# A change to a kernel

A Trainium2 kernel in raw Bass. Each change is traced through the code before it is run; then its result is given, and at the end why.

## The inputs

From the reference program:

~~~python
kernel_name = 'mk_audio_tower_d2_tok_aud1d256_r4_918fa2'
~~~

The reference program's inputs, by name, type and shape:

~~~text
x: float32 [128, 8192]
L0_tok_w1: float32 [16, 2, 3]
L0_tok_b1: float32 [16]
L0_tok_g1: float32 [16]
L0_tok_be1: float32 [16]
L0_tok_m1: float32 [16]
L0_tok_v1: float32 [16]
L0_tok_w2: float32 [64, 16, 3]
L0_tok_b2: float32 [64]
L0_tok_g2: float32 [64]
L0_tok_be2: float32 [64]
L0_tok_m2: float32 [64]
L0_tok_v2: float32 [64]
L0_tok_wq: float32 [8, 64]
L0_tok_bq: float32 [8]
L0_tok_wk: float32 [8, 64]
L0_tok_bk: float32 [8]
L0_tok_wv: float32 [64, 64]
L0_tok_bv: float32 [64]
L0_tok_gamma: float32 []
L0_tok_w3: float32 [128, 64, 4]
L0_tok_b3: float32 [128]
L0_tok_g3: float32 [128]
L0_tok_be3: float32 [128]
L0_tok_m3: float32 [128]
L0_tok_v3: float32 [128]
L0_attn_wqv_w: float32 [1536, 64]
L0_attn_wqv_b: float32 [1536]
L0_attn_wk: float32 [8, 64]
L0_attn_fanin_w: float32 [64, 64]
L0_attn_fanin_b: float32 [64]
L0_ffn_route_id: int32 [64]
L0_ffn_Wi: float32 [128, 64]
L0_ffn_bi: float32 [128]
L0_ffn_Wr: float32 [2, 16, 128, 128]
L0_ffn_br: float32 [2, 16, 128]
L0_ffn_Ws: float32 [2, 1, 128, 128]
L0_ffn_bs: float32 [2, 1, 128]
L0_ffn_Wo: float32 [64, 128]
L0_ffn_bo: float32 [64]
L1_attn_Wq: float32 [64, 512]
L1_attn_bq: float32 [512]
L1_attn_Wk: float32 [64, 512]
L1_attn_bk: float32 [512]
L1_attn_Wv: float32 [64, 512]
L1_attn_bv: float32 [512]
L1_attn_Wu: float32 [512, 64]
L1_attn_bu: float32 [64]
L1_ffn_router_w: float32 [8, 64]
L1_ffn_w1: float32 [8, 64, 64]
L1_ffn_b1: float32 [8, 64]
L1_ffn_w2: float32 [8, 64, 64]
L1_ffn_b2: float32 [8, 64]
~~~

## The kernel

This version passes the check below. Parts that the changes do not touch are left out, as marked.

~~~python
from collections import namedtuple
from contextlib import ExitStack
import concourse.bass as bass
from concourse import mybir
F32 = mybir.dt.float32
I32 = mybir.dt.int32
ALU = mybir.AluOpType
ACT = mybir.ActivationFunctionType
AX = mybir.AxisListType
P = 128
SAMPLES = 128
PAIRS = SAMPLES // 2
TOK = 128
D = 64
HEADS = 8
HID = 128
LAYERS = 2
ROUTES = 16
EXPERTS = 8
GROUP = 8
GROUPS = SAMPLES // GROUP
GP = GROUP // 2
# ... lines 23 to 30 left out
class Part:
    def __init__(self, nc, ctx, name):
        self.nc, self.ctx, self.name, self.mine = nc, ctx, name, []
    def sb(self, name, shape, dt=F32):
        return self.ctx.enter_context(self.nc.sbuf_tensor(f"{self.name}_{name}", shape, dt))
    def sem(self, name):
        s = self.ctx.enter_context(self.nc.semaphore(f"{self.name}_{name}"))
        self.mine.append(s)
        return s
    def sems(self, names):
        return named(**{n: self.sem(n) for n in names.split()})
# ... lines 42 to 47 left out
def spread(ap, axis, size):
    a = ap.unsqueeze(axis)
    shape = list(a.shape)
    shape[axis] = size
    return a.broadcast_to(shape)
def layer_norm_start(dve, nc, n, src, b, s):
    nc.vector.tensor_reduce(b.sum[:], src, AX.X, ALU.add).then_inc(s.ln_sum, 1)
    dve.wait_ge(s.ln_sum, n + 1)
    nc.vector.scalar_tensor_tensor(out=b.xc[:], in0=spread(b.sum[:], 2, D), scalar=-1.0 / D, in1=src,
                                   op0=ALU.mult, op1=ALU.add).then_inc(s.ln_centred, 1)
    dve.wait_ge(s.ln_centred, n + 1)
    nc.vector.tensor_tensor(b.sq[:], b.xc[:], b.xc[:], ALU.mult).then_inc(s.ln_squared, 1)
    dve.wait_ge(s.ln_squared, n + 1)
    nc.vector.tensor_reduce(b.var[:], b.sq[:], AX.X, ALU.add).then_inc(s.ln_sumsq, 1)
    dve.wait_ge(s.ln_sumsq, n + 1)
    nc.vector.tensor_scalar(b.var[:], b.var[:], 1.0 / D, EPS, ALU.mult, ALU.add).then_inc(s.ln_var, 1)
def layer_norm_end(dve, nc, n, b, s):
    dve.wait_ge(s.ln_root, n + 1)
    nc.vector.tensor_tensor(b.xn[:], b.xc[:], spread(b.rstd[:], 2, D), ALU.mult).then_inc(s.ln_done, 1)
def layer_norm_root(pool, nc, n, b, s):
    pool.wait_ge(s.ln_var, n + 1)
    nc.gpsimd.tensor_tensor(b.rstd[:], b.var[:], b.minus_half[:], ALU.pow).then_inc(s.ln_root, 1)
LN_SEMS = "ln_sum ln_centred ln_squared ln_sumsq ln_var ln_root ln_done half_set "
def layer_norm_buffers(part, ns):
    return named(sum=part.sb("ln_sum", [P, ns]), var=part.sb("ln_var", [P, ns]),
                           rstd=part.sb("ln_rstd", [P, ns]), minus_half=part.sb("ln_minus_half", [P, ns]),
                           xc=part.sb("ln_xc", [P, ns, D]), sq=part.sb("ln_sq", [P, ns, D]),
                           xn=part.sb("ln_xn", [P, ns, D]))
def tokenise(nc, A, h, PS):
    with ExitStack() as ctx:
# ... lines 78 to 83 left out
        wv = p.sb("wv", [P, P])
        bqk = p.sb("bqk", [40, 2])
        bv = p.sb("bv", [P, P])
        gamma = p.sb("gamma", [P, 1])
        ident = p.sb("ident", [P, P])
        cols = p.sb("cols", [P, 5, 3])
# ... lines 90 to 94 left out
        warm = p.sb("warm", [P, 1])
# ... lines 96 to 105 left out
        nmax = p.sb("nmax", [P, 2 * GP])
# ... lines 107 to 121 left out
        with nc.Block() as block:
            @block.sync
            def _(sp):
# ... lines 125 to 127 left out
                with sp.Fori(0, TURNS) as i:
                    for j in range(2):
                        n = 2 * i + j
                        sp.wait_ge(x_used[j], i)
                        rows = A.x_rows[bass.ds(n * 16, 16), :]
# ... lines 133 to 202 left out
            def _(act):
# ... lines 204 to 206 left out
                with act.Fori(0, TURNS) as i:
                    for j in range(2):
# ... lines 209 to 219 left out
                        nc.scalar.activation(q[:].rearrange("p a b -> p (a b)"), PS[0:40, 4, :], ACT.Identity,
                                             bias=bqk[:, 0:1]).then_inc(s.q, 1)
# ... lines 222 to 310 left out
    return bass.AP(tensor=a.tensor, offset=a.offset, ap=[[pstep, pn], [TOK + 2, HH], [ROWS, KEYS], [1, 2]])
def l1_attention(nc, A, h, PS):
    with ExitStack() as ctx:
        p = Part(nc, ctx, "l1")
        wq = p.sb("wq", [P, HEADS, P])
        wv = p.sb("wv", [P, 2 * HEADS * D])
        bv = p.sb("bv", [P, 2 * HEADS * D])
        fan = p.sb("fan", [P, P])
        fan_b = p.sb("fan_b", [P, P])
        ident = p.sb("ident", [P, P])
# ... lines 321 to 328 left out
        warm = p.sb("warm", [P, 1])
        ln = layer_norm_buffers(p, 2)
        xT = p.sb("xT", [P, 2, TOK])
        nxT = p.sb("nxT", [P, 2, TOK])
        xpad = p.sb("xpad", [P, 2, 2, TOK])
# ... lines 334 to 353 left out
        o_psum = [p.sem(f"o_psum{m}") for m in range(2)]
# ... lines 355 to 363 left out
        def run(eng, steps):
            steps(None, (0, 0, 0), (1, 1, 0))
            with eng.Fori(0, PAIRS // 2 - 1) as i:
                steps((2 * i, 0, i), (2 * i + 1, 1, i), (2 * i + 2, 0, i + 1))
                steps((2 * i + 1, 1, i), (2 * i + 2, 0, i + 1), (2 * i + 3, 1, i + 1))
            k = PAIRS // 2 - 1
            steps((2 * k, 0, k), (2 * k + 1, 1, k), None)
            steps((2 * k + 1, 1, k), None, None)
        with nc.Block() as block:
# ... lines 373 to 386 left out
            def _(dve):
                dve.wait_ge(s.weights, 16 * len(loads))
                dve.wait_ge(s.zeroed, 3)
                step = 0
# ... lines 391 to 414 left out
                for b in range(2):
                    rows = slice(64 * b, 64 * b + 64)
# ... lines 417 to 423 left out
                def normalise_1(n):
                    hp = h[:, bass.ds(n * 2, 2), :]
                    layer_norm_start(dve, nc, n, hp, ln, s)
                def normalise_2(n):
# ... lines 428 to 430 left out
                    hp = h[:, bass.ds(n * 2, 2), :]
# ... lines 432 to 483 left out
                def add_up(n):
# ... lines 485 to 487 left out
                    hp = h[:, bass.ds(n * 2, 2), :]
                    nc.vector.tensor_tensor(hp, hp, z[:].rearrange("p (b w) -> p b w", b=2), ALU.add)\
                        .then_inc(s.added, 1)
                def step(at, prev, this, nxt):
                    g, m = at // QUADS, at % QUADS
                    if prev and at == 1:
                        take_logits(*prev, KGROUPS - 2)
                    if prev and at == 5:
                        take_logits(*prev, KGROUPS - 1)
                    if this and at >= 9 and m == 1:
                        take_logits(*this, g - 2)
                    if this and at == 1:
                        take_xterm(this[0], this[1])
                    if this and at == 3:
                        take_v(this[0], this[1], 0)
                    if this and at == 6:
                        take_v(this[0], this[1], 1)
                    if nxt and at == 4:
                        normalise_1(nxt[0])
                    if nxt and at == 8:
                        normalise_2(nxt[0])
                    if prev and at == 11:
                        take_eT(prev[0], 0)
                    if prev and at == 16:
                        take_eT(prev[0], 1)
                    if prev and at == 22:
                        gate(*prev)
                    if prev and at == 25:
                        add_up(prev[0])
                    if nxt and at == 27:
                        take_x(nxt[0], nxt[1])
                    if nxt and at == 29:
                        take_q(nxt[0], nxt[1])
                    if this:
                        n, j, _ = this
                        mine = [c for c in range(4) if 4 * m + c in VECTOR_TILES]
                        dve.wait_ge(used[m], n * KGROUPS + g)
                        for c in mine:
                            key = g * KEYS + 4 * c + m
                            nc.vector.tensor_scalar(tiles[:, 4 * m + c, :], qs[:, j, :], xT[:, j, key:key + 1], 0.0,
                                                    ALU.subtract, ALU.max).then_inc(s.tile_vector, 1)
# ... lines 529 to 536 left out
            def _(act):
# ... lines 538 to 558 left out
                def step(at, prev, this, nxt):
                    g, m = at // QUADS, at % QUADS
                    if prev and at in (0, 4, 8):
                        exponentials(*prev, KGROUPS - 3 + g)
                    if this and at >= 12 and m == 0:
                        exponentials(*this, g - 3)
                    if prev and at in (14, 19):
                        take_a(prev[0], prev[1], (at - 14) // 5)
                    if prev and at == 21:
                        gate_exp(*prev)
                    if nxt and at == 31:
                        take_qterm(nxt[0], nxt[1])
                    if this:
                        n, j, _ = this
                        if at == 0:
                            act.wait_ge(s.x, n + 1)
                            act.wait_ge(s.q, n + 1)
                        mine = [c for c in range(4) if 4 * m + c in SCALAR_TILES]
                        act.wait_ge(used[m], n * KGROUPS + g)
                        for c in mine:
                            key = g * KEYS + 4 * c + m
                            nc.scalar.activation(tiles[:, 4 * m + c, :], qs[:, j, :], ACT.Relu,
                                                 bias=nxT[:, j, key:key + 1]).then_inc(s.tile_scalar, 1)
# ... lines 582 to 584 left out
            def _(pe):
# ... lines 586 to 662 left out
                def attend(n, j):
# ... lines 664 to 674 left out
                    mm.then_inc(o_psum[j], 1)
# ... lines 676 to 678 left out
                def step(at, prev, this, nxt):
                    g, m = at // QUADS, at % QUADS
                    if prev and at == 3:
                        transpose_logits(*prev, KGROUPS - 1)
                    if this and at >= 7 and m == 3:
                        transpose_logits(*this, g - 1)
                    if this and at == 1:
                        make_v(this[0], this[1], 1)
                    if prev and at in (6, 11):
                        transpose_e(prev[0], prev[1], (at - 6) // 5)
                    if prev and at in (9, 14):
                        transpose_back(prev[0], (at - 9) // 5)
                    if prev and at == 16:
                        attend(prev[0], prev[1])
                    if prev and at == 20:
                        fan_in(prev[0])
                    if nxt and at == 22:
                        if not prev:
                            pe.wait_ge(s.v, 2 * this[0] + 2)
                        make_x(nxt[0])
                    if nxt and at == 24:
                        if prev:
                            pe.wait_ge(s.z, prev[0] + 1)
                        make_q(nxt[0], nxt[1])
                    if nxt and at == 26:
                        make_qterm(nxt[0], nxt[1])
                    if nxt and at == 28:
                        make_xterm(nxt[0], nxt[1])
                    if nxt and at == 30:
                        make_v(nxt[0], nxt[1], 0)
                    if this:
                        quad(this[0], g, m)
# ... lines 711 to 717 left out
def routed_layers(nc, A, h, PS):
    with ExitStack() as ctx:
# ... lines 720 to 726 left out
        ident = p.sb("ident", [P, P])
# ... lines 728 to 732 left out
        warm = p.sb("warm", [P, 1])
        ln = layer_norm_buffers(p, GROUP)
        xT = p.sb("xT", [P, GP, TOK])
        hid = p.sb("hid", [P, LAYERS + 1, GP, 2, TOK])
        own = p.sb("own", [P, LAYERS, GP, HID + 1])
        res = p.sb("res", [P, GROUP, D])
        s = p.sems(LN_SEMS + "weights ids ones shared residual route_steps route warm xT_psum xT h0_psum "
                   "h0 own o_psum o added")
        hl_psum = [p.sem(f"layer_psum{m}") for m in range(LAYERS)]
        hl = [p.sem(f"layer{m}") for m in range(LAYERS)]
        loads = [(wi[:], A.rt_wi), (wr[:, :, 0:ROUTES, :], A.rt_wr), (ws[:], A.rt_ws), (wo[:], A.rt_wo),
                 (bi[:], A.rt_bi), (bo[:], A.rt_bo), (ident[:], A.ident), (ids[:], A.route_id)]
        with nc.Block() as block:
            @block.sync
            def _(sp):
                for dst, src in loads:
                    sp.dma_start(dst, src).then_inc(s.weights, 16)
            @block.gpsimd
            def _(pool):
                nc.gpsimd.memset(ln.minus_half[:], -0.5).then_inc(s.half_set, 1)
# ... lines 753 to 755 left out
                with pool.Fori(0, GROUPS) as n:
# ... lines 757 to 759 left out
                    for g in range(GP):
                        r = pool.value_load(route[0:1, bass.ds(n * GP + g, 1)], min_val=0, max_val=ROUTES)
                        last = nc.gpsimd.tensor_copy(own[:, :, g, :], wr[:, :, bass.ds(r, 1), :].rearrange(
                            "p l o c -> p (l o) c"))
                        last.then_inc(s.own, 1)
            @block.vector
            def _(dve):
                dve.wait_ge(s.weights, 16 * len(loads))
# ... lines 768 to 778 left out
                nc.vector.tensor_tensor(m1[:], m1[:], m2[:], ALU.mult).then_inc(s.route_steps, 1)
                nc.vector.tensor_scalar(idf[:], idf[:], -float(ROUTES), None, ALU.add).then_inc(s.route_steps, 1)
                dve.wait_ge(s.route_steps, 5)
                nc.vector.tensor_tensor(idf[:], idf[:], m1[:], ALU.mult).then_inc(s.route_steps, 1)
                dve.wait_ge(s.route_steps, 6)
                nc.vector.tensor_scalar(route[:], idf[:], float(ROUTES), None, ALU.add).then_inc(s.route, 1)
                with dve.Fori(0, GROUPS) as n:
                    hg = h[:, bass.ds(n * GROUP, GROUP), :]
                    layer_norm_start(dve, nc, n, hg, ln, s)
                    layer_norm_end(dve, nc, n, ln, s)
                    dve.wait_ge(s.xT_psum, n + 1)
                    nc.vector.tensor_copy(xT[:].rearrange("p a b -> p (a b)"), PS[:, 0, :]).then_inc(s.xT, 1)
                    dve.wait_ge(s.o_psum, n + 1)
                    nc.vector.tensor_tensor(res[:], PS[:, 7, :].rearrange("p (a b) -> p a b", a=GROUP),
                                            spread(bo[:], 1, GROUP), ALU.add).then_inc(s.o, 1)
                    dve.wait_ge(s.o, n + 1)
                    nc.vector.tensor_tensor(hg, hg, res[:], ALU.add).then_inc(s.added, 1)
            @block.scalar
            def _(act):
                act.wait_ge(s.weights, 16 * len(loads))
                nc.scalar.activation(warm[:], bi[:], ACT.Relu).then_inc(s.warm, 1)
                with act.Fori(0, GROUPS) as n:
                    act.wait_ge(s.h0_psum, n + 1)
                    for b in range(2):
                        nc.scalar.activation(hid[:, 0, :, b, :], PS[:, 1 + b, :].rearrange("p (g t) -> p g t", g=GP),
                                             ACT.Relu, bias=bi[:]).then_inc(s.h0, 1)
                    for l in range(LAYERS):
                        for g in range(GP):
                            act.wait_ge(hl_psum[l], GP * n + g // 2 * 2 + 2)
                            nc.scalar.activation(hid[:, l + 1, g], PS[:, 3 + 2 * l + g // 2, (g % 2) * 256:(g % 2) * 256 + 256]
                                                 .rearrange("p (b t) -> p b t", b=2), ACT.Relu,
                                                 bias=own[:, l, g, HID:HID + 1]).then_inc(hl[l], 1)
            @block.tensor
            def _(pe):
                pe.wait_ge(s.weights, 16 * len(loads))
                with pe.Fori(0, GROUPS) as n:
                    pe.wait_ge(s.ln_done, n + 1)
                    for g in range(GP):
                        mm = nc.tensor.transpose(PS[:, 0, g * P:(g + 1) * P],
                                                 ln.xn[:, 2 * g:2 * g + 2, :].rearrange("p b w -> p (b w)"), ident[:])
                    mm.then_inc(s.xT_psum, 1)
                    pe.wait_ge(s.xT, n + 1)
                    for b in range(2):
                        mm = nc.tensor.matmul(PS[:, 1 + b, :], wi[64 * b:64 * b + 64, :],
                                              xT[64 * b:64 * b + 64].rearrange("p a b -> p (a b)"), start=True, stop=True)
                    mm.then_inc(s.h0_psum, 1)
                    pe.wait_ge(s.own, GP * n + GP)
                    for l in range(LAYERS):
                        for g in range(GP):
                            if l == 0:
                                pe.wait_ge(s.h0, 2 * n + 2)
                            else:
                                pe.wait_ge(hl[l - 1], GP * n + g + 1)
                            nc.tensor.matmul(PS[:, 3 + 2 * l + g // 2, (g % 2) * 256:(g % 2) * 256 + 256],
                                             own[:, l, g, 0:HID], hid[:, l, g].rearrange("p b t -> p (b t)"),
                                             start=True, stop=True).then_inc(hl_psum[l], 1)
                    for g in range(GP):
                        pe.wait_ge(hl[LAYERS - 1], GP * n + g + 1)
                        for b in range(2):
                            mm = nc.tensor.matmul(PS[:, 7, (2 * g + b) * D:(2 * g + b + 1) * D], hid[:, LAYERS, g, b, :],
                                                  wo[:], start=True, stop=True)
# ... lines 840 to 878 stand in the diff
                for dst, src in loads:
                    sp.dma_start(dst, src).then_inc(s.weights, 16)
# ... lines 881 to 1026 stand in the diff
        p = Part(nc, ctx, "ex")
        EP = EXPERTS // 2
        rw = p.sb("rw", [P, EXPERTS])
        w1 = p.sb("w1", [P, EP, P])
        w2 = p.sb("w2", [P, EP, D])
        b1 = p.sb("b1", [P, EP])
        b2 = p.sb("b2", [1, 2, 2 * EP * D])
        ones = p.sb("ones", [1, P])
        ident = p.sb("ident", [P, P])
        earlier = p.sb("earlier", [P, EXPERTS, EXPERTS])
        warm = p.sb("warm", [P, 1])
        ln = layer_norm_buffers(p, GROUP)
        xall = p.sb("xall", [P, SAMPLES, D])
        weight = p.sb("weight", [P, SAMPLES, EXPERTS])
        xT = p.sb("xT", [P, GP, TOK])
        prob = p.sb("prob", [P, GP, 2, EXPERTS])
        stat = p.sb("stat", [P, GROUP])
        above = p.sb("above", [P, GROUP, EXPERTS, EXPERTS])
# ... lines 1045 to 1048 left out
        hid = p.sb("hid", [P, 2, EP, GP * TOK])
        part = p.sb("part", [P, 2, EXPERTS, D])
        acc = p.sb("acc", [P, GROUP, D])
        res = p.sb("res", [P, GROUP, D])
        s = p.sems(LN_SEMS + "weights warm x_kept xT_psum xT logit_psum r0 r1 r2 r3 r_exp r4 r5 r6 above tie rank0 rank "
                   "sel r7 r8 r9 weight x_copied wg xT2_psum xT2 y_psum scaled part_sum res out")
        hid_psum = [p.sem(f"hid_psum{m}") for m in range(4)]
        hid_done = [p.sem(f"hid{m}") for m in range(4)]
        loads = [(rw[:], A.ex_rw), (w1[:], A.ex_w1), (w2[:], A.ex_w2), (b1[:], A.ex_b1), (b2[:], A.ex_b2),
                 (ones[:], A.ones), (ident[:], A.ident), (earlier[:], A.earlier)]
        with nc.Block() as block:
            @block.sync
            def _(sp):
                for dst, src in loads:
                    sp.dma_start(dst, src).then_inc(s.weights, 16)
            @block.gpsimd
            def _(pool):
                nc.gpsimd.memset(ln.minus_half[:], -0.5).then_inc(s.half_set, 1)
# ... lines 1067 to 1070 left out
            def _(dve):
                dve.wait_ge(s.weights, 16 * len(loads))
                with dve.Fori(0, GROUPS) as n:
                    hg = h[:, bass.ds(n * GROUP, GROUP), :]
                    layer_norm_start(dve, nc, n, hg, ln, s)
                    layer_norm_end(dve, nc, n, ln, s)
                    dve.wait_ge(s.ln_done, n + 1)
                    nc.vector.tensor_copy(xall[:, bass.ds(n * GROUP, GROUP), :], ln.xn[:])
                    nc.vector.tensor_tensor(hg, hg, ln.xn[:], ALU.add).then_inc(s.x_kept, 1)
                    dve.wait_ge(s.xT_psum, n + 1)
                    nc.vector.tensor_copy(xT[:].rearrange("p a b -> p (a b)"), PS[:, 0, :]).then_inc(s.xT, 1)
# ... lines 1082 to 1087 left out
                    nc.vector.tensor_reduce(stat[:], pv, AX.X, ALU.max, negate=True).then_inc(s.r1, 1)
                    dve.wait_ge(s.r1, n + 1)
                    nc.vector.tensor_tensor(pv, pv, spread(stat[:], 2, EXPERTS), ALU.add).then_inc(s.r2, 1)
                    dve.wait_ge(s.r_exp, n + 1)
                    nc.vector.tensor_reduce(stat[:], pv, AX.X, ALU.add).then_inc(s.r3, 1)
                    dve.wait_ge(s.r3, n + 1)
                    nc.vector.reciprocal(stat[:], stat[:]).then_inc(s.r4, 1)
                    dve.wait_ge(s.r4, n + 1)
                    nc.vector.tensor_tensor(pv, pv, spread(stat[:], 2, EXPERTS), ALU.mult).then_inc(s.r5, 1)
                    dve.wait_ge(s.r5, n + 1)
                    own, other = spread(pv, 3, EXPERTS), spread(pv, 2, EXPERTS)
                    nc.vector.tensor_tensor(above[:], other, own, ALU.is_gt).then_inc(s.above, 1)
                    nc.vector.tensor_tensor(tie[:], other, own, ALU.is_equal).then_inc(s.tie, 1)
# ... lines 1101 to 1103 left out
                    nc.vector.tensor_tensor(tv, tv, spread(ev, 1, GROUP), ALU.mult).then_inc(s.rank0, 1)
# ... lines 1105 to 1108 left out
                    nc.vector.tensor_reduce(rank[:], tie[:], AX.X, ALU.add).then_inc(s.rank, 1)
                    dve.wait_ge(s.rank, n + 1)
                    nc.vector.scalar_tensor_tensor(out=rank[:], in0=rank[:], scalar=2.0, in1=pv, op0=ALU.is_lt,
                                                   op1=ALU.mult).then_inc(s.sel, 1)
                    dve.wait_ge(s.sel, n + 1)
                    nc.vector.tensor_reduce(stat[:], rank[:], AX.X, ALU.add).then_inc(s.r7, 1)
# ... lines 1115 to 1117 left out
                    nc.vector.reciprocal(stat[:], stat[:]).then_inc(s.r9, 1)
                    dve.wait_ge(s.r9, n + 1)
                    nc.vector.tensor_tensor(weight[:, bass.ds(n * GROUP, GROUP), :], rank[:],
                                            spread(stat[:], 2, EXPERTS), ALU.mult).then_inc(s.weight, 1)
            @block.scalar
            def _(act):
                act.wait_ge(s.weights, 16 * len(loads))
                nc.scalar.activation(warm[:], b1[:, 0:1], ACT.Exp).then_inc(s.warm, 1)
                with act.Fori(0, GROUPS) as n:
                    act.wait_ge(s.r2, n + 1)
                    nc.scalar.activation(prob[:], prob[:], ACT.Exp).then_inc(s.r_exp, 1)
            @block.tensor
            def _(pe):
                pe.wait_ge(s.weights, 16 * len(loads))
                with pe.Fori(0, GROUPS) as n:
                    pe.wait_ge(s.ln_done, n + 1)
# ... lines 1134 to 1136 left out
                    mm.then_inc(s.xT_psum, 1)
                    pe.wait_ge(s.xT, n + 1)
                    for g in range(GP):
                        for b in range(2):
                            rows = slice(64 * b, 64 * b + 64)
# ... lines 1142 to 1145 left out
        with nc.Block() as block:
            @block.sync
            def _(sp):
                with sp.Fori(0, GROUPS) as n:
                    sp.wait_ge(s.res, n + 1)
                    sp.dma_start(out_v[:, bass.ds(n * GROUP, GROUP), :], res[:]).then_inc(s.out, 16)
                sp.wait_ge(s.out, 16 * GROUPS)
            @block.gpsimd
            def _(pool):
                with pool.Fori(0, GROUPS) as n:
                    pool.wait_ge(s.xT2_psum, n)
                    nc.gpsimd.tensor_copy(xs[:], xall[:, bass.ds(n * GROUP, GROUP), :]).then_inc(s.x_copied, 1)
                    pool.wait_ge(s.scaled, 2 * GP * n)
                    nc.gpsimd.tensor_copy(wg[:], weight[:, bass.ds(n * GROUP, GROUP), :]).then_inc(s.wg, 1)
            @block.vector
            def _(dve):
                with dve.Fori(0, GROUPS) as n:
                    dve.wait_ge(s.xT2_psum, n + 1)
                    nc.vector.tensor_copy(xT[:].rearrange("p a b -> p (a b)"), PS[:, 0, :]).then_inc(s.xT2, 1)
                    dve.wait_ge(s.wg, n + 1)
                    for g in range(GP):
                        for a in range(2):
# ... lines 1168 to 1172 left out
                            nc.vector.tensor_tensor(part[:, :, a * EP:(a + 1) * EP, :],
                                                    PS[:, 5 + a, :].rearrange("p (b e d) -> p b e d", b=2, d=D),
                                                    spread(w, 3, D), ALU.mult).then_inc(s.scaled, 1)
                        dve.wait_ge(s.scaled, 2 * (n * GP + g) + 2)
                        nc.vector.tensor_reduce(acc[:, 2 * g:2 * g + 2, :], part[:].rearrange("p b e d -> p b d e"),
                                                AX.X, ALU.add).then_inc(s.part_sum, 1)
                    dve.wait_ge(s.part_sum, (n + 1) * GP)
                    dve.wait_ge(s.out, 16 * n)
                    nc.vector.tensor_tensor(res[:], h[:, bass.ds(n * GROUP, GROUP), :], acc[:], ALU.add)\
                        .then_inc(s.res, 1)
            @block.scalar
            def _(act):
                nc.scalar.activation(warm[:], b1[:, 0:1], ACT.Gelu).then_inc(s.warm, 1)
# ... lines 1186 to 1193 left out
            def _(pe):
                with pe.Fori(0, GROUPS) as n:
# ... lines 1196 to 1209 left out
                    for g in range(GP):
# ... lines 1211 to 1213 left out
                        for b in range(2):
                            for e in range(EP):
                                for a in range(2):
                                    rows = slice(64 * a, 64 * a + 64)
# ... lines 1218 to 1229 left out
def _columns(np, *vectors):
    return np.stack([np.tile(v, P // v.shape[0]) for v in vectors], axis=1)
def _layouts(np, I):
# ... lines 1233 to 1256 left out
    bqk = np.zeros((40, 2), f)
# ... lines 1258 to 1264 left out
    wqv = I["L0_attn_wqv_w"]
    q = wqv[0:HEADS * D].reshape(HEADS, D, D).transpose(2, 0, 1)
    wq = np.zeros((2, D, HEADS, 2, D), f)
    fan = np.zeros((2, D, 2, D), f)
    for b in range(2):
        wq[b, :, :, b, :] = q
        fan[b, :, b, :] = I["L0_attn_fanin_w"].T
    out["l1_wq"] = wq.reshape(P, HEADS, P)
    out["l1_wv"] = np.tile(wqv[HEADS * D:].T, (2, 1))
    out["l1_bv"] = np.broadcast_to(I["L0_attn_wqv_b"][HEADS * D:], (P, 2 * HEADS * D))
    out["l1_bq"] = np.tile(I["L0_attn_wqv_b"][0:HEADS * D].reshape(HEADS, D).T, (2, 1))
    out["wk_rows"] = np.broadcast_to(I["L0_attn_wk"].reshape(HEADS * D), (P, HEADS * D))
    out["wk_cols"] = np.tile(I["L0_attn_wk"].T, (2, 1))
    out["fan_w"] = fan.reshape(P, P)
    out["fan_b"] = np.broadcast_to(np.tile(I["L0_attn_fanin_b"], 2), (P, P))
    out["own_key"] = (np.arange(P)[:, None] // ROWS == np.arange(KEYS)[None, :]).astype(f)
    out["rt_wi"] = np.tile(I["L0_ffn_Wi"].T, (2, 1))
    out["rt_bi"] = I["L0_ffn_bi"][:, None]
    out["rt_wr"] = np.concatenate([I["L0_ffn_Wr"].transpose(3, 0, 1, 2), I["L0_ffn_br"].transpose(2, 0, 1)[..., None]], axis=3)
    out["rt_ws"] = np.concatenate([I["L0_ffn_Ws"][:, 0].transpose(2, 0, 1), I["L0_ffn_bs"][:, 0].T[..., None]], axis=2)
    out["rt_wo"] = I["L0_ffn_Wo"].T
    out["rt_bo"] = np.broadcast_to(I["L0_ffn_bo"], (P, D))
    out["route_id"] = I["L0_ffn_route_id"].reshape(1, PAIRS)
    out["ca_wqk"] = np.tile(np.stack([I["L1_attn_Wq"], I["L1_attn_Wk"]], axis=1), (2, 1, 1))
    out["ca_wv"] = np.tile(I["L1_attn_Wv"], (2, 1))
# ... lines 1290 to 1296 stand in the diff
    out["ex_rw"] = np.tile(I["L1_ffn_router_w"].T, (2, 1))
    out["ex_w1"] = np.tile(w1.transpose(2, 0, 1, 3).reshape(D, EXPERTS // 2, P), (2, 1, 1))
    out["ex_w2"] = I["L1_ffn_w2"].reshape(EXPERTS // 2, P, D).transpose(1, 0, 2)
    out["ex_b1"] = I["L1_ffn_b1"].reshape(EXPERTS // 2, P).T
    b2 = I["L1_ffn_b2"].reshape(EXPERTS // 2, 2, D).transpose(1, 0, 2).reshape(1, 2, 1, EXPERTS // 2 * D)
    out["ex_b2"] = np.broadcast_to(b2, (1, 2, 2, EXPERTS // 2 * D)).reshape(1, 2, EXPERTS * D)
    out["ones"] = np.ones((1, P), f)
    out["earlier"] = np.broadcast_to(np.tril(np.ones((EXPERTS, EXPERTS), f), -1), (P, EXPERTS, EXPERTS))
    return {n: np.ascontiguousarray(a) for n, a in out.items()}
def kernel(**inputs):
    import numpy as _np
    import concourse.bacc as _bacc
    from concourse import mybir as _mybir
    from concourse.bass_utils import run_bass_kernel_spmd as _run
    nc = _bacc.Bacc("TRN2", target_bir_lowering=False, num_devices=1)
    laid = _layouts(_np, {n: _np.asarray(a) for n, a in inputs.items()})
    arrays, aps = {}, {}
# ... lines 1314 to 1316 left out
    aps["out"] = nc.dram_tensor("out_dram", (SAMPLES, TOK, D), _mybir.dt.float32, kind="ExternalOutput").ap()
# ... lines 1318 to 1320 left out
~~~

## The check

Each version is built for the chip and then run in the instruction-level simulator with its race detector on. The run must end, and the outputs must be finite and agree with the reference within bounds. A version can fail by a data race, a semaphore race, a deadlock, NaN or inf, wrong values, a read of memory that it has not written, or a refusal by the build. The simulator fills memory that was never written with NaN and refuses most reads of bytes that still belong to an earlier tile.

## Change 1, to the kernel above

~~~diff
--- before.py
+++ after.py
@@ -840,39 +840,55 @@
                     mm.then_inc(s.o_psum, 1)
         p.end()
 MASKED = -1e30
+CG = 4
+CGROUPS = SAMPLES // CG
+HPAIRS = HEADS // 2
+def count(value):
+    return max(value, 0) if isinstance(value, int) else value
 def causal_attention(nc, A, h, PS):
     with ExitStack() as ctx:
         p = Part(nc, ctx, "ca")
-        HPAIRS = HEADS // 2
         wqk = p.sb("wqk", [P, 2, HEADS * D])
         wv = p.sb("wv", [P, HEADS * D])
         wu = p.sb("wu", [P, HPAIRS, D])
         bqk = p.sb("bqk", [P, 2, HPAIRS])
         bv = p.sb("bv", [P, HEADS * D])
-        bu = p.sb("bu", [P, D])
+        bu = p.sb("bu", [P, 1])
         ident = p.sb("ident", [P, P])
         mask = p.sb("mask", [P, TOK])
         later = p.sb("later", [P, 1])
         warm = p.sb("warm", [P, 1])
-        ln = layer_norm_buffers(p, GROUP)
-        xT = p.sb("xT", [P, GP, TOK])
-        qk = p.sb("qk", [P, 2, HPAIRS, 2, GP * TOK])
-        v = p.sb("v", [P, GROUP, HEADS * D])
+        ln = layer_norm_buffers(p, CG)
+        xpad = p.sb("xpad", [P, 2, CG // 2, 2, TOK])
+        q = p.sb("q", [P, 2, HPAIRS, CG, TOK])
+        kpad = p.sb("kpad", [P, 2, HPAIRS, CG, 2, TOK])
+        v = p.sb("v", [P, 2, CG, HEADS * D])
         sc = p.sb("sc", [P, 2, HEADS, TOK])
-        nmax = p.sb("nmax", [P, HEADS])
+        nmax = p.sb("nmax", [P, 2, HEADS])
         pr = p.sb("pr", [P, 2, HEADS, TOK])
-        tot = p.sb("tot", [P, HEADS])
-        prT = p.sb("prT", [P, 2, HEADS, TOK])
-        out = p.sb("out", [P, 2, HEADS * D])
-        outT = p.sb("outT", [P, 2, HPAIRS, TOK])
-        res = p.sb("res", [P, GROUP, D])
-        s = p.sems(LN_SEMS + "weights warm xT_psum xT q k v scores masked nmax shifted exp tot recip rinv "
-                   "prT_psum prT o_psum out outT_psum outT u_psum u added")
-        proj = [p.sem(f"proj{m}") for m in range(4)]
-        proj_used = [p.sem(f"proj_used{m}") for m in range(4)]
-        NPROJ = 2 * HPAIRS * 2 + GROUP
+        tot = p.sb("tot", [P, 2, HEADS])
+        prT = p.sb("prT", [P, HEADS, TOK])
+        outT = p.sb("outT", [P, HPAIRS, CG, TOK])
+        uT = p.sb("uT", [P, CG, TOK])
+        s = p.sems(LN_SEMS + "weights warm zeroed x_psum xpad q_psum q k_psum k_low k_high v_psum v scores masked nmax "
+                   "exp recip rinv norm prT_psum prT o_psum outT uT_psum uT u_psum half_added added")
         loads = [(wqk[:], A.ca_wqk), (wv[:], A.ca_wv), (wu[:], A.ca_wu), (bqk[:], A.ca_bqk), (bv[:], A.ca_bv),
                  (bu[:], A.ca_bu), (ident[:], A.ident), (mask[:], A.mask), (later[:], A.later)]
+        SKEW = 3
+        def run(eng, step):
+            def group(n, slot):
+                for b in range(CG):
+                    step(n, slot, b)
+            for n in range(-SKEW, 2):
+                group(n, n % 2)
+            middle = (CGROUPS - SKEW) // 2
+            with eng.Fori(1, middle) as i:
+                group(2 * i, 0)
+                group(2 * i + 1, 1)
+            for n in range(2 * middle, CGROUPS + 1):
+                group(n, n % 2)
+        def there(first, b=0):
+            return not isinstance(first, int) or 0 <= first + b < SAMPLES
         with nc.Block() as block:
             @block.sync
             def _(sp):
@@ -881,146 +897,185 @@
             @block.gpsimd
             def _(pool):
                 nc.gpsimd.memset(ln.minus_half[:], -0.5).then_inc(s.half_set, 1)
+                nc.gpsimd.memset(xpad[:], 0.0).then_inc(s.zeroed, 1)
+                nc.gpsimd.memset(kpad[:], 0.0).then_inc(s.zeroed, 1)
                 pool.wait_ge(s.half_set, 1)
-                with pool.Fori(0, GROUPS) as n:
-                    layer_norm_root(pool, nc, n, ln, s)
+                with pool.Fori(0, CGROUPS) as g:
+                    layer_norm_root(pool, nc, g, ln, s)
             @block.vector
             def _(dve):
                 dve.wait_ge(s.weights, 16 * len(loads))
-                with dve.Fori(0, GROUPS) as n:
-                    hg = h[:, bass.ds(n * GROUP, GROUP), :]
-                    layer_norm_start(dve, nc, n, hg, ln, s)
-                    layer_norm_end(dve, nc, n, ln, s)
-                    dve.wait_ge(s.xT_psum, n + 1)
-                    nc.vector.tensor_copy(xT[:].rearrange("p a b -> p (a b)"), PS[:, 4, :]).then_inc(s.xT, 1)
-                    for c in range(2 * HPAIRS, NPROJ):
-                        r = c % 4
-                        dve.wait_ge(proj[r], n * (NPROJ // 4) + c // 4 + 1)
-                        if c < 4 * HPAIRS:
-                            hp, b = (c - 2 * HPAIRS) // 2, c % 2
-                            nc.vector.tensor_scalar(qk[:, 1, hp, b, :], PS[:, r, :], bqk[:, 1, hp:hp + 1], None, ALU.add)\
-                                .then_inc(proj_used[r], 1)
-                        else:
-                            nc.vector.tensor_tensor(v[:, c - 4 * HPAIRS, :], PS[:, r, :], bv[:], ALU.add)\
-                                .then_inc(proj_used[r], 1)
-                    def softmax_in(b):
-                        m = n * GROUP + b
-                        dve.wait_ge(s.scores, m + 1)
+                dve.wait_ge(s.zeroed, 2)
+                def step(n, slot, b):
+                    t = CG * n + b
+                    if there(t):
+                        dve.wait_ge(s.exp, t + 1)
+                        nc.vector.reciprocal(tot[:, b % 2], tot[:, b % 2]).then_inc(s.recip, 1)
+                    if there(t + 3):
+                        vslot = slot if b == 0 else 1 - slot
+                        dve.wait_ge(s.v_psum, t + 4)
+                        dve.wait_ge(s.o_psum, count(t - 4))
+                        nc.vector.tensor_tensor(v[:, vslot, (b + 3) % CG, :], PS[:, 0, :], bv[:], ALU.add)\
+                            .then_inc(s.v, 1)
+                    if there(t):
+                        dve.wait_ge(s.recip, t + 1)
+                        nc.vector.tensor_scalar(tot[:, b % 2], tot[:, b % 2], later[:], None, ALU.mult).then_inc(s.rinv, 1)
+                        dve.wait_ge(s.rinv, t + 1)
+                        nc.vector.tensor_tensor(pr[:, b % 2], pr[:, b % 2], spread(tot[:, b % 2], 2, TOK), ALU.mult)\
+                            .then_inc(s.norm, 1)
+                    if there(t + 2):
+                        dve.wait_ge(s.scores, t + 3)
                         nc.vector.scalar_tensor_tensor(
-                            out=sc[:, b % 2], in0=PS[:, 2 * (b % 2):2 * (b % 2) + 2, :].rearrange("p a (h t) -> p (a h) t", t=TOK),
+                            out=sc[:, b % 2], in0=PS[:, 2:4, :].rearrange("p a (h t) -> p (a h) t", t=TOK),
                             scalar=D ** -0.5, in1=spread(mask[:], 1, HEADS), op0=ALU.mult, op1=ALU.add)\
                             .then_inc(s.masked, 1)
-                        dve.wait_ge(s.masked, m + 1)
-                        nc.vector.tensor_reduce(nmax[:], sc[:, b % 2], AX.X, ALU.max, negate=True).then_inc(s.nmax, 1)
-                        dve.wait_ge(s.nmax, m + 1)
-                        nc.vector.tensor_tensor(sc[:, b % 2], sc[:, b % 2], spread(nmax[:], 2, TOK), ALU.add)\
-                            .then_inc(s.shifted, 1)
-                    softmax_in(0)
-                    for b in range(GROUP):
-                        m = n * GROUP + b
-                        if b + 1 < GROUP:
-                            softmax_in(b + 1)
-                        dve.wait_ge(s.exp, m + 1)
-                        nc.vector.tensor_reduce(tot[:], pr[:, b % 2], AX.X, ALU.add).then_inc(s.tot, 1)
-                        dve.wait_ge(s.tot, m + 1)
-                        nc.vector.reciprocal(tot[:], tot[:]).then_inc(s.recip, 1)
-                        dve.wait_ge(s.recip, m + 1)
-                        nc.vector.tensor_scalar(tot[:], tot[:], later[:], None, ALU.mult).then_inc(s.rinv, 1)
-                        dve.wait_ge(s.rinv, m + 1)
-                        dve.wait_ge(s.o_psum, m + 1)
-                        nc.vector.tensor_tensor(
-                            out[:, b % 2].rearrange("p (h a w) -> p h a w", a=2, w=D),
-                            PS[:, 6, :].rearrange("p (h a w) -> p h a w", a=2, w=D),
-                            spread(tot[:].rearrange("p (a h) -> p h a", a=2), 3, D), ALU.mult).then_inc(s.out, 1)
-                        dve.wait_ge(s.u_psum, m + 1)
-                        nc.vector.tensor_tensor(res[:, b, :], PS[:, 7, 0:D], bu[:], ALU.add).then_inc(s.u, 1)
-                    dve.wait_ge(s.u, n * GROUP + GROUP)
-                    nc.vector.tensor_tensor(hg, hg, res[:], ALU.add).then_inc(s.added, 1)
+                        dve.wait_ge(s.masked, t + 3)
+                        nc.vector.tensor_reduce(nmax[:, b % 2], sc[:, b % 2], AX.X, ALU.max, negate=True)\
+                            .then_inc(s.nmax, 1)
+                    if there(CG * (n + 2)) and b == 0:
+                        dve.wait_ge(s.x_psum, n + 3)
+                        xv = PS[:, 7, 0:CG // 2 * TOK].rearrange("p (a t) -> p a t", t=TOK)
+                        dve.wait_ge(s.v_psum, count(CG * (n + 1)))
+                        nc.vector.tensor_copy(xpad[0:64, slot, :, 0, :], xv[0:64])
+                        nc.vector.tensor_copy(xpad[64:128, slot, :, 1, :], xv[64:128]).then_inc(s.xpad, 1)
+                    if there(t + 6):
+                        kslot = 1 - slot if b < 2 else slot
+                        hp = (b + 2) % CG
+                        dve.wait_ge(s.k_psum, t + 7)
+                        dve.wait_ge(s.scores, count(CG * n + (0 if b < 2 else CG)))
+                        nc.vector.tensor_scalar(kpad[0:64, kslot, hp, :, 0, :],
+                                                PS[0:64, 1, :].rearrange("p (a t) -> p a t", t=TOK),
+                                                bqk[0:64, 1, hp:hp + 1], None, ALU.add).then_inc(s.k_low, 1)
+                    if there(CG * (n - 1)) and b == 1:
+                        dve.wait_ge(s.u_psum, n)
+                        uv = PS[:, 7, :].rearrange("p (a c w) -> p a c w", a=CG, c=2)
+                        hg = h[:, bass.ds(CG * (n - 1), CG), :]
+                        nc.vector.tensor_tensor(hg, hg, uv[:, :, 0, :], ALU.add).then_inc(s.half_added, 1)
+                        dve.wait_ge(s.half_added, n)
+                        nc.vector.tensor_tensor(hg, hg, uv[:, :, 1, :], ALU.add).then_inc(s.added, 1)
+                    if there(CG * (n + 3)) and b == 2:
+                        layer_norm_start(dve, nc, n + 3, h[:, bass.ds(CG * (n + 3), CG), :], ln, s)
+                    if there(CG * (n + 3)) and b == 3:
+                        dve.wait_ge(s.x_psum, n + 3)
+                        layer_norm_end(dve, nc, n + 3, ln, s)
+                run(dve, step)
             @block.scalar
             def _(act):
                 act.wait_ge(s.weights, 16 * len(loads))
+                act.wait_ge(s.zeroed, 2)
                 nc.scalar.activation(warm[:], later[:], ACT.Exp).then_inc(s.warm, 1)
-                with act.Fori(0, GROUPS) as n:
-                    for c in range(2 * HPAIRS):
-                        r, hp, b = c % 4, c // 2, c % 2
-                        act.wait_ge(proj[r], n * (NPROJ // 4) + c // 4 + 1)
-                        nc.scalar.activation(qk[:, 0, hp, b, :], PS[:, r, :], ACT.Identity, bias=bqk[:, 0, hp:hp + 1])\
-                            .then_inc(proj_used[r], 1)
-                    for b in range(GROUP):
-                        m = n * GROUP + b
-                        act.wait_ge(s.shifted, m + 1)
-                        nc.scalar.activation(pr[:, b % 2], sc[:, b % 2], ACT.Exp).then_inc(s.exp, 1)
-                        act.wait_ge(s.prT_psum, m + 1)
-                        nc.scalar.activation(prT[:, b % 2], PS[:, 4:6, :].rearrange("p a (h t) -> p (a h) t", t=TOK),
+                def step(n, slot, b):
+                    t = CG * n + b
+                    if there(t - 1):
+                        act.wait_ge(s.o_psum, t)
+                        nc.scalar.activation(outT[:, :, (b - 1) % CG, :], PS[:, 6, :].rearrange("p (a t) -> p a t", t=TOK),
+                                             ACT.Copy).then_inc(s.outT, 1)
+                    if there(t + 1):
+                        e = (b + 1) % 2
+                        act.wait_ge(s.nmax, t + 2)
+                        act.wait_ge(s.prT_psum, count(t))
+                        for c in range(HEADS):
+                            last = nc.scalar.activation(pr[:, e, c, :], sc[:, e, c, :], ACT.Exp, bias=nmax[:, e, c:c + 1],
+                                                        accum_out=tot[:, e, c:c + 1])
+                        last.then_inc(s.exp, 1)
+                    if there(t):
+                        act.wait_ge(s.prT_psum, t + 1)
+                        nc.scalar.activation(prT[:], PS[:, 4:6, :].rearrange("p a (h t) -> p (a h) t", t=TOK),
                                              ACT.Copy).then_inc(s.prT, 1)
-                        act.wait_ge(s.outT_psum, m + 1)
-                        nc.scalar.activation(outT[:, b % 2].rearrange("p a b -> p (a b)"), PS[:, 7, :], ACT.Copy)\
-                            .then_inc(s.outT, 1)
+                    if there(t + 6):
+                        kslot = 1 - slot if b < 2 else slot
+                        hp = (b + 2) % CG
+                        act.wait_ge(s.scores, count(CG * n + (0 if b < 2 else CG)))
+                        act.wait_ge(s.q_psum, t + 7)
+                        nc.scalar.activation(q[:, kslot, hp].rearrange("p a t -> p (a t)"), PS[:, 0, :], ACT.Identity,
+                                             bias=bqk[:, 0, hp:hp + 1]).then_inc(s.q, 1)
+                        act.wait_ge(s.k_psum, t + 7)
+                        act.wait_ge(s.k_low, t + 7)
+                        nc.scalar.activation(kpad[64:128, kslot, hp, :, 1, :],
+                                             PS[64:128, 1, :].rearrange("p (a t) -> p a t", t=TOK), ACT.Identity,
+                                             bias=bqk[64:128, 1, hp:hp + 1]).then_inc(s.k_high, 1)
+                    if there(CG * (n - 1)) and b == 0:
+                        act.wait_ge(s.uT_psum, n)
+                        nc.scalar.activation(uT[:].rearrange("p a t -> p (a t)"), PS[:, 7, :], ACT.Identity, bias=bu[:])\
+                            .then_inc(s.uT, 1)
+                run(act, step)
             @block.tensor
             def _(pe):
                 pe.wait_ge(s.weights, 16 * len(loads))
-                with pe.Fori(0, GROUPS) as n:
-                    pe.wait_ge(s.ln_done, n + 1)
-                    for g in range(GP):
-                        mm = nc.tensor.transpose(PS[:, 4, g * P:(g + 1) * P],
-                                                 ln.xn[:, 2 * g:2 * g + 2, :].rearrange("p b w -> p (b w)"), ident[:])
-                    mm.then_inc(s.xT_psum, 1)
-                    pe.wait_ge(s.xT, n + 1)
-                    pe.wait_ge(s.masked, n * GROUP)
-                    for c in range(NPROJ):
-                        r, b = c % 4, c % 2
-                        pe.wait_ge(proj_used[r], n * (NPROJ // 4) + c // 4)
-                        rows = slice(64 * b, 64 * b + 64)
-                        if c < 4 * HPAIRS:
-                            i, hp = c // (2 * HPAIRS), (c // 2) % HPAIRS
-                            mm = nc.tensor.matmul(PS[:, r, :], wqk[rows, i, hp * P:(hp + 1) * P],
-                                                  xT[rows].rearrange("p a b -> p (a b)"), start=True, stop=True)
-                        else:
-                            mm = nc.tensor.matmul(PS[:, r, :], xT[rows, (c - 4 * HPAIRS) // 2, :], wv[rows, :],
+                def step(n, slot, b):
+                    t = CG * n + b
+                    other = 1 - slot
+                    if there(t + 2):
+                        kslot, kb = (slot, b + 2) if b < 2 else (other, b - 2)
+                        made = CG * n + CG if b < 2 else CG * n + 2 * CG
+                        pe.wait_ge(s.q, made)
+                        pe.wait_ge(s.k_high, made)
+                        pe.wait_ge(s.masked, t + 2)
+                        for hp in range(HPAIRS):
+                            mm = nc.tensor.matmul(PS[:, 2 + hp // 2, (hp % 2) * 2 * TOK:(hp % 2 + 1) * 2 * TOK],
+                                                  q[:, kslot, hp, kb, :],
+                                                  kpad[:, kslot, hp, kb].rearrange("p a t -> p (a t)"),
                                                   start=True, stop=True)
-                        mm.then_inc(proj[r], 1)
-                    for r in range(4):
-                        pe.wait_ge(proj_used[r], (n + 1) * (NPROJ // 4))
-                    def scores(b):
-                        if b >= 2:
-                            pe.wait_ge(s.masked, n * GROUP + b - 1)
-                        for hp in range(HPAIRS):
-                            for a in range(2):
-                                rows = slice(64 * a, 64 * a + 64)
-                                cols = slice((b // 2) * TOK, (b // 2 + 1) * TOK)
-                                mm = nc.tensor.matmul(PS[:, 2 * (b % 2) + a, hp * TOK:(hp + 1) * TOK],
-                                                      qk[rows, 0, hp, b % 2, cols], qk[rows, 1, hp, b % 2, cols],
-                                                      start=True, stop=True)
                         mm.then_inc(s.scores, 1)
-                    scores(0)
-                    for b in range(GROUP):
-                        m = n * GROUP + b
-                        if b + 1 < GROUP:
-                            scores(b + 1)
-                        pe.wait_ge(s.exp, m + 1)
-                        pe.wait_ge(s.prT, m)
+                    if there(t):
+                        pe.wait_ge(s.norm, t + 1)
+                        pe.wait_ge(s.prT, t)
                         for c in range(HEADS):
                             mm = nc.tensor.transpose(PS[:, 4 + c // 4, (c % 4) * TOK:(c % 4 + 1) * TOK], pr[:, b % 2, c, :],
                                                      ident[:])
                         mm.then_inc(s.prT_psum, 1)
-                        pe.wait_ge(s.prT, m + 1)
-                        pe.wait_ge(s.out, m)
+                    if there(CG * (n - 1)) and b == 0:
+                        pe.wait_ge(s.outT, CG * n)
+                        if there(CG * (n + 2)):
+                            pe.wait_ge(s.xpad, n + 3)
+                        for hp in range(HPAIRS):
+                            a = hp % 2
+                            mm = nc.tensor.matmul(PS[64 * a:64 * a + 64, 7, :], wu[:, hp, :],
+                                                  outT[:, hp].rearrange("p a t -> p (a t)"), start=(hp < 2), stop=(hp >= 2))
+                        mm.then_inc(s.uT_psum, 1)
+                    if there(t + 6):
+                        xslot = other if b < 2 else slot
+                        hp = (b + 2) % CG
+                        xv = xpad[:, xslot].rearrange("p a c t -> p (a c t)")
+                        if b == 2:
+                            pe.wait_ge(s.xpad, n + 3)
+                        pe.wait_ge(s.v, count(t + 4))
+                        if not there(t + 4):
+                            pe.wait_ge(s.q, t + 6)
+                        nc.tensor.matmul(PS[:, 0, :], wqk[:, 0, hp * P:(hp + 1) * P], xv, start=True, stop=True)\
+                            .then_inc(s.q_psum, 1)
+                        pe.wait_ge(s.k_high, t + 6)
+                        nc.tensor.matmul(PS[:, 1, :], wqk[:, 1, hp * P:(hp + 1) * P], xv, start=True, stop=True)\
+                            .then_inc(s.k_psum, 1)
+                    if there(CG * (n - 1)) and b == 1:
+                        pe.wait_ge(s.uT, n)
+                        for m in range(CG):
+                            mm = nc.tensor.transpose(PS[:, 7, m * TOK:(m + 1) * TOK], uT[:, m, :], ident[:])
+                        mm.then_inc(s.u_psum, 1)
+                    if there(t + 4):
+                        if there(t + 6):
+                            pe.wait_ge(s.q, t + 7)
+                        else:
+                            pe.wait_ge(s.v, t + 4)
+                        nc.tensor.matmul(PS[:, 0, :], xpad[:, other, b // 2, b % 2, :], wv[:], start=True, stop=True)\
+                            .then_inc(s.v_psum, 1)
+                    if there(t):
+                        pe.wait_ge(s.prT, t + 1)
+                        pe.wait_ge(s.v, t + 1)
+                        pe.wait_ge(s.outT, t)
                         for c in range(HEADS):
-                            head = 2 * (c % HPAIRS) + c // HPAIRS
-                            mm = nc.tensor.matmul(PS[:, 6, head * D:(head + 1) * D], prT[:, b % 2, c, :],
-                                                  v[:, b, head * D:(head + 1) * D], start=True, stop=True)
+                            hp, a = c // 2, c % 2
+                            mm = nc.tensor.matmul(PS[64 * a:64 * a + 64, 6, hp * TOK:(hp + 1) * TOK],
+                                                  v[:, slot, b, c * D:(c + 1) * D], prT[:, c, :], start=True, stop=True)
                         mm.then_inc(s.o_psum, 1)
-                        pe.wait_ge(s.out, m + 1)
-                        pe.wait_ge(s.u, m)
-                        for hp in range(HPAIRS):
-                            mm = nc.tensor.transpose(PS[:, 7, hp * TOK:(hp + 1) * TOK], out[:, b % 2, hp * P:(hp + 1) * P],
-                                                     ident[:])
-                        mm.then_inc(s.outT_psum, 1)
-                        pe.wait_ge(s.outT, m + 1)
-                        for hp in range(HPAIRS):
-                            mm = nc.tensor.matmul(PS[:, 7, 0:D], outT[:, b % 2, hp, :], wu[:, hp, :],
-                                                  start=(hp == 0), stop=(hp == HPAIRS - 1))
-                        mm.then_inc(s.u_psum, 1)
+                    if there(CG * (n + 3)) and b == 3:
+                        pe.wait_ge(s.ln_done, n + 4)
+                        pe.wait_ge(s.added, count(n))
+                        for m in range(CG // 2):
+                            mm = nc.tensor.transpose(PS[:, 7, m * P:(m + 1) * P],
+                                                     ln.xn[:, 2 * m:2 * m + 2, :].rearrange("p b w -> p (b w)"), ident[:])
+                        mm.then_inc(s.x_psum, 1)
+                run(pe, step)
         p.end()
 def experts(nc, A, h, PS):
     with ExitStack() as ctx:
@@ -1290,7 +1345,7 @@
     out["ca_wu"] = I["L1_attn_Wu"].reshape(HEADS // 2, P, D).transpose(1, 0, 2)
     out["ca_bqk"] = np.stack([I["L1_attn_bq"], I["L1_attn_bk"]]).reshape(2, HEADS // 2, P).transpose(2, 0, 1)
     out["ca_bv"] = np.broadcast_to(I["L1_attn_bv"], (P, HEADS * D))
-    out["ca_bu"] = np.broadcast_to(I["L1_attn_bu"], (P, D))
+    out["ca_bu"] = np.concatenate([I["L1_attn_bu"], np.zeros(D, f)])[:, None]
     out["mask"] = np.triu(np.full((P, TOK), MASKED, f))
     out["later"] = (np.arange(P) > 0).astype(f)[:, None]
     w1 = I["L1_ffn_w1"].reshape(EXPERTS // 2, 2, D, D)
~~~

### Trace

**Step 1. Hunks in order.**
- Hunk 1 (840): adds `CG = 4`, `CGROUPS = 32`, `HPAIRS`, `count`. Buffers become `xpad`, `q`, `kpad`, `v`, `sc`, `pr`, `tot`, `prT`, `outT`, `uT`. `bu` becomes `[P, 1]`. The ring semaphores go. `run` and `there` are new.
- Hunk 2 (881): rewrites all engine streams as `step(n, slot, b)` with `t = 4n + b`. Bank 0 holds q and v, bank 1 k, banks 2-3 scores, banks 4-5 transposed `pr`, bank 6 the attention output, bank 7 x, uT and u.
- Hunk 3 (1290): `ca_bu` becomes a column, the bias over 64 zeros.

**Step 2. Loop coverage.** `range(-3, 2)` gives n = -3..1. `middle = (32-3)//2 = 14`, so `Fori(1, 14)` covers n = 2..27 and the tail is n = 28..32. In the loop `there` is always true: at n = 2, `CG*(n-1)` = 4 and `t-1` = 7; at n = 27, b = 3, `t+6` = 117 and `CG*(n+3)` = 120. All are valid. Unrolled, -3 % 2 = 1 keeps the slot parity.

**Step 3. Space.** Per partition: `kpad` 32 KiB, `q` 16, `v` 16, `sc` and `pr` 16, `outT` 8, `xpad` 4, `prT` 4, `wqk` 4, and about 11 for the rest. With 32 KiB for `h`, that is near 143 KiB, well below the roughly 208 KiB usable.

**Step 4. x into `xpad`.** Do the halves line up? A transpose of `ln.xn[:, 2*m:2*m+2, :]` puts sample 2m on partitions 0-63 and 2m+1 on 64-127. The copies fill `xpad[0:64, slot, :, 0, :]` and `xpad[64:128, slot, :, 1, :]`, each `[64, 2, 128]`; the rest was zeroed and guarded by `dve.wait_ge(s.zeroed, 2)`. The tiled weights then work over K = 128. Overwriting group n's slot waits `s.v_psum` at 4(n+1), the last reader of that slot, since its q/k matmuls stand earlier in the PE queue.

**Step 5. q, k and scores.** Unit u = t+6 has `hp = (b+2) % 4`, group n+1 for b < 2 and n+2 otherwise, and `kslot` agrees. Group n+2 replaces n, guarded by `count(CG*n + CG)` on `s.scores`. The score matmul for sample t+2 waits `made` = 4n+4 for b < 2, which is all units of group n. Bank 1 goes PE, DVE low half, then ACT high half after `act.wait_ge(s.k_low, t + 7)`; the next PE write waits `s.k_high` at t+6. That bank is ordered in every step from unit 0 on.

**Step 6. Softmax.** Does the two-deep `tot` survive? ACT writes it for sample t+2 after `s.nmax` reaches t+3, an increment that follows `norm` of sample t in the DVE queue. `pr` reuse waits `prT_psum` at t', when the sample two earlier has been transposed. `sc` reuse follows the DVE wait on `s.exp` at t+1. The RAW pairs `recip`, `rinv`, `masked` each have a wait.

**Step 7. Output side.** Bank 6 writes wait `s.outT` at t. Output slices start at partition 0 or 64. The Wu products put hp = 0, 2 in the low half and 1, 3 in the high half; `start=(hp < 2)` clears different quadrants, as the Trainium skill's PSUM page has zero regions per bank and quadrant. `bu` is added only in the low half and both halves are added to `h`. Bank 7 runs x, `s.xpad` n+3, uT, `s.uT`, u, `s.added` n, x. For n = 4: x group 6 was read (7), uT group 3, added 4. These values agree.

**Step 8. Bank 0, steady state.** Its users are q(t+6), read by ACT, then v(t+4), read by DVE. q waits `s.v` at t+4, meaning v of samples through t+3 has been read. v waits `s.q` at t+7. At t = 40: q unit 46 waits v 44, v sample 44 waits q 47. Ordered. In the tail, at t = 122 there is no q; v sample 126 waits `s.v` at 126, the previous reader. Ordered.

**Step 9. Bank 0, first trips.** Before any v exists, q must wait on the previous q reader:
`pe.wait_ge(s.v, count(t + 4))` then `if not there(t + 4): pe.wait_ge(s.q, t + 6)`.
- t = -6 (n = -2, b = 2): q unit 0, v 0, q 0. No earlier user in this stage.
- t = -5: unit 1, v 0; `there(-1)` is false, so it waits q 1. Ordered.
- t = -4 (n = -1, b = 0): unit 2. `count(0)` = 0 is met at once. `there(0)` is true, so the `s.q` wait is skipped. The previous bank user is q unit 1, since at t = -5 `there(t + 4)` is false and no v matmul was issued. Its reader is ACT's `nc.scalar.activation(q[:, kslot, hp]..., PS[:, 0, :], ...)`, raising `s.q` to 2.
Is anything waiting for that 2?

**Step 10. Indirect orders.** Between q unit 1 and q unit 2 the PE waits `s.k_high` at 1, which covers only ACT work through unit 0. At b = 3 it waits `s.ln_done` at 2 and `s.added` at 0. `ln_done` 2 follows DVE's `k_low` of unit 1, which needs `k_psum` 2 from the PE and nothing from ACT beyond unit 0. Pool's root depends on DVE only. In step t = -4 the scores, `norm` and `outT` parts are absent: `there(-2)`, `there(-4)` and `there(-8)` are false. So no path leads from ACT's read of unit 1 to the write of unit 2. DVE work probably delays the PE for long enough, but that is timing and not order. The Trainium skill's PSUM page says that an engine pair on one bank and quadrant at once collides and must be semaphore-guarded.

**Step 11. Correction check and remaining starts.** At t = -3, q waits v 1, and v sample 0 waited q 3 at t = -4, so the gap is a single step. Bank 0's v wait at t = -4 is proper but comes after the q matmul.

**Step 12. Deadlock.** At b = 0 the PE waits `s.xpad` n+3; DVE reaches it after scores t+3, issued earlier in the same PE step, v_psum t+4 from step t-1, and exp from ACT step t-1. ACT's exp in step t needs nmax t+2 from DVE step t-1. No cycle appears.

**Step 13. Forecast.** Layout, space and steady-state counts hold. The one fault is the unordered PE write of q unit 2 into bank 0 against the ACT read of unit 1 at n = -1, b = 0. It is present in every build of this stream, and the race detector is expected to report it.

Verdict before the run: it fails with a data race (chance of passing: 9 in 100).

### Result

The version failed with a data race.

~~~text
PsumBankConflict: PSUM bank conflict (core 0): PE WRITE(banks) and the earlier Activation READ(banks) both use PSUM bank 0, partitions 0-31, and nothing orders them: the earlier instruction is Activation instruction #5127 and engine PE is only synchronized with Activation instructions through #5126.
Prior Instruction I-6102 : ACT Activation wait:S[ca_q_psum]>=2 out=[dt.float32@ca_q_set+512:[[4096, 128], [1, 512]]] in=[dt.float32@banks_set:[[4096, 128], [1, 512]], dt.float32@ca_bqk_set+1:[[8, 128], [1, 1]], 1, 0] func=ActivationFunctionType.Identity  update:S[ca_q]++1
Current Instruction I-6824 :  PE Matmult wait:S[ca_v]>=0 out=[dt.float32@banks_set:[[4096, 128], [1, 512]]] in=[dt.float32@ca_xpad_set:[[1024, 128], [1, 512]], dt.float32@ca_wqk_set+256:[[1024, 128], [1, 128]]] start_tensor_calc=True stop_tensor_calc=True tile_size=(128, 128) tile_position=(0, 0)  update:S[ca_q_psum]++1
~~~

## Trying a fix

Step 9 found this: I-6102, Activation #5127 with `ca_q_psum` >= 2, is the bank 0 read of q unit 1; I-6824 is PE's unit 2 write, behind only `ca_v` >= 0. PE is synchronised through #5126. The test must ask whether sample t+3, not t+4, exists.

~~~diff
--- before.py
+++ after.py
@@ -1041,5 +1041,5 @@
                             pe.wait_ge(s.xpad, n + 3)
                         pe.wait_ge(s.v, count(t + 4))
-                        if not there(t + 4):
+                        if not there(t + 3):
                             pe.wait_ge(s.q, t + 6)
                         nc.tensor.matmul(PS[:, 0, :], wqk[:, 0, hp * P:(hp + 1) * P], xv, start=True, stop=True)\
~~~

At t = -4 `there(-1)` is false, so PE waits for `s.q` at 2 before unit 2; at t = -3 `s.v` at 1 takes over. Unit 1's q and k matmuls are already issued and its ACT read does not need unit 2, so no cycle arises. Looped and tail steps are unchanged. Bank 7's tail order through `s.norm` recounts well; a numerical fault hidden behind the race is the remaining risk. Chance of passing: 87 in 100.

The patched version passed the check.

The run confirms the forecast: the conflict is gone, and no second fault shows under this check; the patched version was not run on a chip. The patch cures the fault. `there(t + 3)` differs from `there(t + 4)` at t = -4 alone among steps that issue a q product, so later steps keep their waits.

## Why change 1 failed

The PSUM page of the Trainium skill has two engines on one bank and quadrant kept apart by a semaphore. Before the change, `pe.wait_ge(proj_used[r], n * (NPROJ // 4) + c // 4)` counted every earlier read of a q, k or v product in that ring bank, whichever engine made it.

Without a wait for ACT's read of q unit 1 a chip has no order either; an overlap raises a collision and spoils data. Whether the timing overlaps there was not run.

The trace in hindsight. The forecast was right. Steps 9 and 10 decided it, and both hold: the skipped `s.q` wait, and the absence of any indirect path beyond unit 0's high half. Step 1 says too much where it has all engine streams rewritten as `step(n, slot, b)`: only the DVE, ACT and PE streams are, while the sync stream is unchanged and Pool keeps a loop of its own. The verdict does not rest on that.

The pass of the patched version bears out, in the simulator, the steady-state orders of steps 4 to 8 and the absence of deadlock argued in step 12.

To carry over. When a shared buffer, such as a PSUM bank, alternates between two users and the wait for one stands in for the other, check the first trips: if only one of the two is waited for, the choice must follow which user was really issued last, not whether the next one will be.
